# A change to a kernel

A Trainium2 kernel in raw Bass. Each change is traced through the code before it is run; then its result is given, and at the end why.

## The inputs

The reference program's inputs, by name, type and shape:

~~~text
x: float32 [4, 512, 256]
ctx_1024: float32 [4, 64, 256]
L0_attn_w_q: float32 [256, 256]
L0_attn_w_k: float32 [256, 256]
L0_attn_w_v: float32 [256, 256]
L0_attn_w_o: float32 [256, 256]
L0_xattn_wq: float32 [256, 256]
L0_xattn_bq: float32 [256]
L0_xattn_wk: float32 [256, 256]
L0_xattn_bk: float32 [256]
L0_xattn_wv: float32 [256, 256]
L0_xattn_bv: float32 [256]
L0_xattn_wo: float32 [256, 256]
L0_xattn_bo: float32 [256]
L0_ffn_router_w: float32 [8, 256]
L0_ffn_w1: float32 [8, 1024, 256]
L0_ffn_w2: float32 [8, 256, 1024]
~~~

## The kernel

This version passes the check below. Parts that the changes do not touch are left out, as marked.

~~~python
from contextlib import ExitStack
import concourse.bass as bass
from concourse import mybir
F32 = mybir.dt.float32
BF16 = mybir.dt.bfloat16
F32R = mybir.dt.float32r
I32 = mybir.dt.int32
U32 = mybir.dt.uint32
ALU = mybir.AluOpType
ACT = mybir.ActivationFunctionType
AX = mybir.AxisListType
P = 128
NB, S, D = 4, 512, 256
H, HD = 16, 16
SC = 64
T = NB * S
NT = T // P
QT = S // P
KD = D // P
NE, FF = 8, 1024
KF = FF // P
HG = 4
NU = H // HG
VW = 32
# ... lines 25 to 41 left out
HB = H // 2
NHB = 2 * NB
NUN = NB * NU
KBUF = 4
# ... lines 46 to 50 left out
def ring_order():
    order = [("q", 0), ("k", 0), ("q", 1), ("k", 1), ("v", 0, 0), ("v", 0, 1), ("q", 2), ("k", 2),
             ("v", 1, 0), ("v", 1, 1), ("q", 3), ("k", 3)]
    for w in range(NUN):
        for k in range(MT):
# ... lines 56 to 58 left out
            if k == QK_AT and w - 2 in K_IN:
                order.append(("k", K_IN[w - 2]))
            if k == V_AT and w - 2 in V_IN:
                order.append(("v",) + V_IN[w - 2])
            if w > 0 and k == (FIRST_TURN_AT if w == 1 else TURN_AT):
                order.append(("turn", w - 1))
# ... lines 65 to 71 stand in the diff
def decoder_layer(nc, x, xT, ctxT, wqT, wkT, wvT, woT, xwq, xbq, xwk, xbk, xwv, xbv, xwo, xbo,
                  rwT, w1T, w2T, out):
    ctx = ExitStack()
    KB = 1024
    BASE = 16512
    R_CONST = BASE
    R_Q = R_CONST + 11 * KB + 768
    R_K = R_Q + 64 * KB
    R_V = R_K + 64 * KB
    R_O = R_V + 16 * KB
    R_P = R_O + 32 * KB
    R_END = R_P + 20 * KB
    assert R_END <= nc.sbuf_usable_end, (R_END, nc.sbuf_usable_end)
    place = {}
    def sb(name, cols, dt, region, rows=P):
        width = cols * (2 if dt == BF16 else 4)
        at = place.get(region, region)
        place[region] = at + (width + 31) // 32 * 32
        return nc.alloc_sbuf_tensor_at(name, [rows, cols], dt, offset=at)
# ... lines 91 to 98 left out
    ahead = sb("ahead", 3, F32, R_CONST)
# ... lines 100 to 142 left out
    place[W_REG] = W_REG
# ... lines 144 to 151 left out
    place[R_Q] = R_Q + 48 * KB
    xTb = [sb(f"xTb{b}", KD * S, F32, R_Q) for b in range(NB)]
    assert place[R_Q] <= R_K
    oT = sb("oT", NB * NU * S, F32, R_O)
    probs = [sb(f"probs{i}", S, F32, R_P) for i in range(8)]
    vu = [sb(f"vu{i}", QT * HG * VW, F32, R_P) for i in range(2)]
    wn = D * KD
    place[R_V] = R_V
    xr = sb("xr", NT * D, F32, R_V)
# ... lines 161 to 177 stand in the diff
    KW = NB * HB * SC
    place[R_K] = R_K
    for e in range(2, NE):
        place[R_Q + 8 * KB * e] = R_Q + 8 * KB * e
    k2h = [sb(f"k2h{m}", KW, F32R, R_K) for m in range(KD)]
    k2l = [sb("k2l0", KW, F32R, R_K), at_expert(5, "k2l1", KW, F32R)]
# ... lines 184 to 200 stand in the diff
    mres2 = sb("mres2", H * QT, F32, R_P)
    m32 = sb("m32", QT * MAXW, BF16, R_P)
    mT2 = sb("mT2", S, BF16, R_P, MAXW)
    assert place[R_P] <= R_END
    Y_REG = R_K + 48 * KB
# ... lines 206 to 220 left out
    place[R_Q] = R_Q
    wexp = sb("wexp", NE * EW, F32, R_Q)
    place[R_O] = R_O
# ... lines 224 to 236 left out
    ps = ctx.enter_context(nc.psum_tensor("ps", [P, 8, 512], F32))
# ... lines 238 to 249 left out
    s_k2h = sem("k2_high_blocks_ready")
    s_k2l = sem("k2_low_blocks_ready")
# ... lines 252 to 268 left out
    s_xn = sem("x_normed")
    s_tp3 = sem("x_turned")
    s_xTs = sem("x_turned_copied")
    s_q2 = sem("q2_proj_ready")
    s_q2t = sem("q2_ready")
    s_qh = sem("q2_high_ready")
    s_ql = sem("q2_low_ready")
    s_m2r = sem("max2_scores_ready")
    s_m2f = sem("max2_scores_used")
# ... lines 278 to 280 left out
    s_m2c = sem("max2_copied")
    s_e2 = sem("scores2_ready")
    s_exp2 = sem("probs2_ready")
    s_pv2 = sem("pv2_done")
    s_oev2 = sem("o2_ready")
# ... lines 286 to 290 left out
    s_rt = sem("routing_step")
# ... lines 292 to 341 left out
    LG_STEP, SEL_STEP, POS_STEP, RT = 2, 17, 18, 21
# ... lines 343 to 351 left out
    def k_cols(w, h):
        return (w * HG + h) % (KBUF * HB) * S
# ... lines 354 to 360 stand in the diff
        part = parts[hb % 2][qk]
        engine.tensor_tensor(part[:, 2 * S:3 * S], tmp[hb % 2][qk][:, :], part[:, S:2 * S],
                             ALU.subtract).then_inc(s_p3[hb % 2], 1)
    @block.sync
    def _(sp):
# ... lines 366 to 383 left out
        def load_stacks(hb):
# ... lines 385 to 392 left out
            at = hb * HB * S
# ... lines 394 to 397 left out
            at = hb % KBUF * HB * S
# ... lines 399 to 428 left out
        def load_residual(b):
            sp.wait_ge(s_vu, 2 + NU * (b + 1))
# ... lines 431 to 434 left out
        sp.wait_ge(s_pv, (NB - 1) * NU * QT)
# ... lines 436 to 447 left out
        def load_expert(e):
            sp.dma_start(wexp[:, ds(e * EW, KF * D)].rearrange("p (k n) -> p k n", k=KF),
                         w2T[ds(e, 1)].rearrange("e (k p) n -> p (e k) n", p=P)).then_inc(s_we, 16)
        x_v = xr[:, :].rearrange("p (n d) -> p n d", d=D)
        def store_x2(b):
            sp.wait_ge(s_xn, tiles_of(1, b) + QT)
            for k, dst in enumerate((x2d, acc)):
# ... lines 455 to 469 stand in the diff
                sp.wait_ge(s_mm1, t - 1)
            sp.dma_start(w1c[j % 2][:, :].rearrange("p (k f) -> p k f", k=KD),
# ... lines 472 to 506 left out
    def _(pool):
# ... lines 508 to 510 left out
        pool.memset(ahead[:, 0:1], 0.0).then_inc(s_oev, 1)
        pool.memset(ahead[:, 1:2], 0.0)
        pool.memset(ahead[:, 2:3], 0.0).then_inc(s_mrow[1], 16)
# ... lines 514 to 547 left out
        def max_parts(w):
# ... lines 549 to 554 left out
            pool.tensor_tensor(rs[:, :], mx[:, :], out3[:, 0, :], ALU.subtract).then_inc(s_msplit, 1)
# ... lines 556 to 558 left out
            pool.tensor_tensor(out3[:, 2, :], rs[:, :], out3[:, 1, :], ALU.subtract).then_inc(s_m3, 1)
# ... lines 560 to 585 left out
        for m, step, n, start in ((first_row, T, NE, 0), (steps, P, CAP, 0), (numbers, 1, NSLOT, 0), (falling, -1, NE, NE), (steps1, P, CAP, P)):
# ... lines 587 to 617 left out
        def k2_blocks(out, part, m):
            pool.tensor_tensor(out[:, :].rearrange("p (b h k) -> p b h k", h=HB, k=SC),
                               part[:, m * NB * SC:(m + 1) * NB * SC].rearrange("p (b k) -> p b k", k=SC).unsqueeze(2)
                               .to_broadcast([P, NB, HB, SC]),
                               mine[:, :].unsqueeze(1).unsqueeze(3).to_broadcast([P, NB, HB, SC]), ALU.mult).then_inc(s_k2l, 1)
        for m in range(KD):
            k2_blocks(k2l[m], k2tl, m)
        def rstd_of(ph, b):
            e = E_AT[ph, b]
            pool.wait_ge(s_ve, 2 * e + 2)
            pool.tensor_tensor(rstd[ph][:, :], ve[ph][:, :], halves[:, 0:QT], ALU.pow).then_inc(s_pow, 1)
            pool.wait_ge(s_pow, e + 1)
            pool.tensor_tensor(nmr[ph][:, :], nm[ph][:, :], rstd[ph][:, :], ALU.mult).then_inc(s_rstd, 1)
        def add_bias(b):
# ... lines 632 to 656 stand in the diff
            return (NB - 1) * S if t < EARLY else T
# ... lines 658 to 660 left out
        def gather(t):
            for group, (lo, hi) in enumerate(META_GROUPS):
                if t == lo:
                    pool.wait_ge(s_mt[group], 16 * (hi - lo))
            if t >= 2:
                pool.wait_ge(s_tpx, t - 1)
            pool.indirect_dma_start(xt[t % 2][:, :], None, x2d[0:known(t), :],
                                    bass.IndirectOffsetOnAxis(slot_meta(t, 0).bitcast(U32), 0),
                                    **checked(t)).then_inc(s_g[t % 2], 16)
# ... lines 670 to 678 left out
            pool.memset(xt[i][:, :], 0.0).then_inc(s_xt0, 1)
# ... lines 680 to 689 stand in the diff
                    pool.wait_ge(s_x2l[k], 16)
# ... lines 691 to 696 stand in the diff
            pool.tensor_tensor(frs[:, sl], fve[:, sl], halves[:, 0:QT], ALU.pow).then_inc(s_fr, 1)
# ... lines 698 to 700 left out
    def _(act):
# ... lines 702 to 707 left out
        def part2(hb, qk):
            act.wait_ge(s_mfree, ready("qk"[qk], hb))
            act.activation(parts[hb % 2][qk][:, S:2 * S], tmp[hb % 2][qk][:, :], ACT.Copy).then_inc(s_p2, 1)
        def copy_o2(ph, b, t):
            n = tiles_of(ph, b) + t
            act.wait_ge(s_tp2, n + 1)
            act.activation(o2[n % 2][:, :], ps[:, 2, 0:D], ACT.Copy).then_inc(s_o2, 1)
        FIRST_O2 = {9: 0, 11: 1, 13: 2, 15: 3}
        def exps(u):
            for n in range(HG * QT):
# ... lines 718 to 729 left out
                if u == NUN - 1 and n in FIRST_O2:
                    copy_o2(0, 0, FIRST_O2[n])
# ... lines 732 to 735 left out
                part2(hb, qk)
        for u in range(NUN):
            exps(u)
        def copy_xT(ph, b, pair):
            act.wait_ge(s_tp3, 2 * E_AT[ph, b] + pair + 1)
            if ph == 0:
                act.wait_ge(s_q2, KD * b)
            else:
                act.wait_ge(s_lg, b)
            act.activation(xTs[ph][:, :].rearrange("p (k t) -> p k t", k=KD)[:, :, 2 * P * pair:2 * P * (pair + 1)],
                           ps[:, 4, :].rearrange("p (k t) -> p k t", k=KD), ACT.Copy).then_inc(s_xTs, 1)
        def normalise(ph, b):
            act.wait_ge(s_rstd, E_AT[ph, b] + 1)
            for t in range(QT):
                n = QT * b + t
                act.activation(xr[:, n * D:(n + 1) * D], ybuf[ph][t][:, :], ACT.Identity, bias=nmr[ph][:, t:t + 1],
                               scale=rstd[ph][:, t:t + 1]).then_inc(s_xn, 1)
        def q2_out(b, m):
            act.wait_ge(s_q2, KD * b + m + 1)
            act.wait_ge(s_ql, b)
            act.activation(q2t[:, m * S:(m + 1) * S], ps[:, ring2(m), :], ACT.Identity, bias=bq4_s[:, m:m + 1],
# ... lines 757 to 763 stand in the diff
                act.wait_ge(s_pv2, NU * (b - 1) + p // 2 + 1)
            act.activation(probs2[p][:, :], ps[:, ring2(p), :], ACT.Exp).then_inc(s_exp2, 1)
        def o2_out(b, g):
            act.wait_ge(s_pv2, NU * b + g + 1)
            act.activation(oT[:, (NU * b + g) * S:(NU * b + g + 1) * S], ps[:, 7, :], ACT.Copy).then_inc(s_oev2, 1)
        def router_exp(b):
            act.wait_ge(s_rt, RT * b + LG_STEP)
            act.activation(pr[:, :], lg[:, :], ACT.Exp).then_inc(s_rx, 1)
        act.wait_ge(s_bq4, 1)
        act.wait_ge(s_k2l, KD)
        act.wait_ge(s_k2h, KD)
# ... lines 775 to 805 stand in the diff
            if x is not None:
                exp2(x, 4)
                exp2(x, 5)
                o2_out(x, 1)
            if e2 is not None:
                copy_o2(1, e2, 3)
            if x is not None:
# ... lines 813 to 840 stand in the diff
                copy_xtT(4 * i + j + 2, j + 2)
        for t in range(NSLOT // 4 * 4, NSLOT):
            if t + 1 < NSLOT:
                gelu(t + 1, t + 1)
            if t + 2 < NSLOT:
                copy_xtT(t + 2, t + 2)
# ... lines 847 to 851 left out
    def _(dve):
        def rest_of_part1(hb, qk):
# ... lines 854 to 856 left out
            dve.scalar_tensor_tensor(
                out=tmp[hb % 2][qk][:, :], in0=ps[:, ring_bank("qk"[qk], hb), :],
                scalar=SCALE if qk == 0 else 1.0, in1=parts[hb % 2][qk][:, 0:S],
                op0=ALU.mult, op1=ALU.subtract).then_inc(s_mfree, 1)
# ... lines 861 to 908 left out
        def context_v():
            dve.wait_ge(s_c, 1)
            dve.wait_ge(s_late, 16 * 11)
            dve.tensor_tensor(v2all[:, :].rearrange("p (b n) -> p b n", b=NB), bank(0, 2).rearrange("p (b n) -> p b n", b=NB),
                              bv_s[:, :].unsqueeze(1).to_broadcast([P, NB, D]), ALU.add).then_inc(s_v2, 1)
            dve.tensor_scalar(bq4_s[:, :], bq_s[:, :], SCALE, None, ALU.mult).then_inc(s_bq4, 1)
        def context_k():
# ... lines 916 to 922 left out
            dve.tensor_tensor(k2tl[:, :], k2t[:, :], k2th[:, :], ALU.subtract).then_inc(s_k2p, 1)
        def k2_high_blocks(m):
            dve.wait_ge(s_fill, FILLED)
            dve.tensor_tensor(k2h[m][:, :].rearrange("p (b h k) -> p b h k", h=HB, k=SC),
                              k2th[:, m * NB * SC:(m + 1) * NB * SC].rearrange("p (b k) -> p b k", k=SC).unsqueeze(2)
                              .to_broadcast([P, NB, HB, SC]),
                              mine[:, :].unsqueeze(1).unsqueeze(3).to_broadcast([P, NB, HB, SC]), ALU.mult).then_inc(s_k2h, 1)
# ... lines 930 to 940 left out
        def norm_o(ph, b, t):
            n = tiles_of(ph, b) + t
            o_v = ps[:, 0, :].rearrange("p (h c) -> p h c", c=VW)
            dve.wait_ge(s_tp1, n + 1)
            dve.reciprocal(rec[n % 2][:, :].unsqueeze(2), o_v[:, :, HD:HD + 1]).then_inc(s_rec, 1)
            dve.wait_ge(s_rec, n + 1)
            dve.tensor_tensor(osb[n % 2][:, :].rearrange("p (h d) -> p h d", d=HD), o_v[:, :, 0:HD],
                              rec[n % 2][:, :].unsqueeze(2).to_broadcast([P, H, HD]), ALU.mult).then_inc(s_on, 1)
        def add_residual(ph, b, t):
            n, row = tiles_of(ph, b) + t, QT * b + t
            dve.wait_ge(s_op, n + 1)
            if t == 0:
                dve.wait_ge(*((s_xb, b + 1) if ph == 1 else (s_xr[b], 16)))
                if b > 0:
                    dve.wait_ge(s_xn, tiles_of(ph, b - 1) + QT)
            dve.tensor_tensor(ybuf[ph][t][:, :], ps[:, 3, 0:D], xr[:, row * D:(row + 1) * D],
                              ALU.add).then_inc(s_y, 1)
            dve.wait_ge(s_y, n + 1)
            dve.bn_stats(bst[ph][t][:, :], ybuf[ph][t][:, :]).then_inc(s_bn, 1)
# ... lines 960 to 966 left out
        def first_end():
# ... lines 968 to 970 left out
            for t in range(2):
                norm_o(0, 0, 2 + t)
                add_residual(0, 0, t)
            k2_high_blocks(1)
            for t in range(2, QT):
                add_residual(0, 0, t)
        for u in range(NUN):
# ... lines 978 to 984 stand in the diff
            dve.tensor_reduce(nmx2[:, t * H + m * HB:t * H + (m + 1) * HB], ps[:, ring2(i), :].rearrange("p (h k) -> p h k", k=SC),
                              AX.X, ALU.max, negate=True).then_inc(s_m2f, 1)
        def max2_parts(b):
            dve.wait_ge(s_m2f, NP * (b + 1))
            dve.wait_ge(s_m2t, b)
            out3 = m32[:, :].rearrange("p (a r) -> p a r", r=3)
            dve.tensor_copy(out3[:, :, 0], nmx2[:, :]).then_inc(s_m2s, 1)
            dve.wait_ge(s_m2s, 3 * b + 1)
            dve.tensor_tensor(mres2[:, :], nmx2[:, :], out3[:, :, 0], ALU.subtract).then_inc(s_m2s, 1)
            dve.wait_ge(s_m2s, 3 * b + 2)
            dve.tensor_copy(out3[:, :, 1], mres2[:, :]).then_inc(s_m2s, 1)
            dve.wait_ge(s_m2s, 3 * b + 3)
            dve.tensor_tensor(out3[:, :, 2], mres2[:, :], out3[:, :, 1], ALU.subtract).then_inc(s_m2p, 1)
# ... lines 998 to 1004 stand in the diff
            return v.unsqueeze(2).to_broadcast([P, QT, NE])
# ... lines 1006 to 1010 left out
        def step(ins):
            done[0] += 1
            ins.then_inc(s_rt, 1)
            dve.wait_ge(s_rt, done[0])
        def router_logits(b):
            assert done[0] == RT * b
            dve.wait_ge(s_lg, b + 1)
            logits = ps[:, router_bank(b), 0:QT * NE].rearrange("p (t e) -> p t e", e=NE)
            step(dve.tensor_reduce(rmx[:, :], logits, AX.X, ALU.max, negate=True))
            step(dve.tensor_tensor(v3(lg), logits, over_experts(rmx[:, :]), ALU.add))
            assert done[0] == RT * b + LG_STEP
        def probabilities(b):
            dve.wait_ge(s_rx, b + 1)
            step(dve.tensor_reduce(rsum[:, :], v3(pr), AX.X, ALU.add))
            step(dve.reciprocal(rsum[:, :], rsum[:, :]))
            step(dve.tensor_tensor(v3(pr), v3(pr), over_experts(rsum[:, :]), ALU.mult))
        def choose(b, k):
            weight = meta[k][:, :].rearrange("p (n c) -> p n c", c=2)[:, QT * b:QT * (b + 1), 1]
            step(dve.tensor_reduce(weight, v3(pr), AX.X, ALU.max))
            step(dve.tensor_tensor(v3(same), v3(pr), over_experts(weight), ALU.is_equal))
            step(dve.tensor_tensor(v3(same), v3(same), over_tiles(falling[:, :]), ALU.mult))
            step(dve.tensor_reduce(first[:, :], v3(same), AX.X, ALU.max))
            step(dve.tensor_tensor(choice(k), over_tiles(falling[:, :]), over_experts(first[:, :]), ALU.is_equal))
        def second_choice(b):
            step(dve.scalar_tensor_tensor(out=v3(pr), in0=choice(0), scalar=-2.0, in1=v3(pr), op0=ALU.mult, op1=ALU.add))
            choose(b, 1)
            step(dve.tensor_tensor(v3(sel), choice(0), choice(1), ALU.add))
            assert done[0] == RT * b + SEL_STEP
        def slots(b):
# ... lines 1040 to 1080 left out
        def plan_early():
# ... lines 1082 to 1092 left out
        def plan_rest():
# ... lines 1094 to 1098 left out
            plan_step(dve.tensor_tensor(room[:, :], ntile[:, :], done_early[:, 0:NE], ALU.subtract))
            tiles_before(room[:, :])
            plan_step(dve.tensor_scalar(spare[:, :], ntile[:, :], -1.0, float(CAP), ALU.mult, ALU.add))
# ... lines 1102 to 1119 stand in the diff
                row_max2(x, 4)
# ... lines 1121 to 1127 stand in the diff
                row_max2(x, 6)
                row_max2(x, 7)
# ... lines 1130 to 1136 stand in the diff
                norm_o(1, e2, 0)
            if x is not None:
                max2_T(x)
            if r is not None:
                choose(r, 0)
            if e2 is not None:
# ... lines 1143 to 1145 left out
            if e2 is not None:
                norm_o(1, e2, 2)
                add_residual(1, e2, 0)
            if r is not None:
                slots(r)
# ... lines 1151 to 1166 stand in the diff
                dve.wait_ge(s_sc, 16 * (t - 1))
            dve.tensor_scalar(yw[t % 2][:, :], ps[:, 4 + t % 2, 0:D], slot_meta(t, 1), None, ALU.mult).then_inc(s_yw, 1)
        for group, (lo, hi) in enumerate(META_GROUPS):
# ... lines 1170 to 1175 stand in the diff
            dve.wait_ge(s_fin[b], 16)
            for n in tiles:
# ... lines 1178 to 1190 left out
    def _(pe):
# ... lines 1192 to 1205 left out
        def project(hb, qk):
# ... lines 1207 to 1212 left out
            for k in range(KD):
                mm = pe.matmul(ps[:, ring_bank("qk"[qk], hb), :],
                               (wq_p, wk_p)[qk][:, k * D + m * P:k * D + (m + 1) * P],
                               xTb[b][:, k * S:(k + 1) * S], start=(k == 0), stop=(k == KD - 1))
            mm.then_inc(s_mready, 1)
        def project_v(b, i):
# ... lines 1219 to 1221 left out
            for half in range(2):
                for k in range(KD):
                    t = k * S + (2 * i + half) * P
                    mm = pe.matmul(ps[:, ring_bank("v", b, i), half * D:(half + 1) * D], xTb[b][:, t:t + P],
                                   wv_s[:, k * D:(k + 1) * D], start=(k == 0), stop=(k == KD - 1))
            mm.then_inc(s_mready, 1)
# ... lines 1228 to 1256 left out
        def pv(u, kt):
# ... lines 1258 to 1261 left out
            for h in range(HG):
                mm = pe.matmul(ps[VW * h:VW * (h + 1), 7, :],
                               vu[u % 2][:, (kt * HG + h) * VW:(kt * HG + h + 1) * VW],
                               probs[(kt % 2) * HG + h][:, :], start=(kt == 0), stop=(kt == QT - 1))
            mm.then_inc(s_pv, 1)
        def turn_o(ph, b, t):
# ... lines 1268 to 1270 left out
            pe.wait_ge(*((s_oev, NU * (b + 1) + 1) if ph == 0 else (s_oev2, NU * (b + 1))))
            for g in range(NU):
                at = (b * NU + g) * S + t * P
                mm = pe.transpose(ps[:, 0, g * P:(g + 1) * P], oT[:, at:at + P], identf[:, :])
            mm.then_inc(s_tp1, 1)
        def turn_back(ph, b, t):
# ... lines 1277 to 1279 left out
            for k in range(KD):
                mm = pe.transpose(ps[:, 2, k * P:(k + 1) * P], osb[n % 2][:, k * P:(k + 1) * P], identf[:, :])
            mm.then_inc(s_tp2, 1)
        def out_proj(ph, b, t):
# ... lines 1284 to 1287 left out
            for k in range(KD):
                mm = pe.matmul(ps[:, 3, 0:D], o2[n % 2][:, k * P:(k + 1) * P],
                               (wo_s, xwo_s)[ph][:, k * D:(k + 1) * D], start=(k == 0), stop=(k == KD - 1))
            mm.then_inc(s_op, 1)
        def end_step(ph, b, step):
            if 1 <= step <= QT:
                turn_back(ph, b, step - 1)
            if step < QT:
                turn_o(ph, b, step)
            if step >= 2:
                out_proj(ph, b, step - 2)
        HALVES = (3, 4, 3, 3, 3)
        FIRST_END = {5: 0, 7: 1, 9: 2, 11: 3, 13: 4, 15: 5}
        def unit(u):
            w, at, turned = u + 2, 0, False
# ... lines 1303 to 1327 left out
        def context_v():
            pe.wait_ge(s_late, 16 * 11)
            pe.wait_ge(s_mfree, ready("turn", NUN - 1))
            for i in range(2):
                for b in range(NB):
                    for k in range(KD):
                        mm = pe.matmul(ps[i * SC:(i + 1) * SC, b // 2, (b % 2) * D:(b % 2 + 1) * D],
                                       ctx_s[:, k * NB * SC + b * SC:k * NB * SC + (b + 1) * SC],
                                       xwv_s[:, k * D:(k + 1) * D], start=(k == 0), stop=(k == KD - 1))
            mm.then_inc(s_c, 1)
        def context_k():
            for m in range(KD):
                for k in range(KD):
                    mm = pe.matmul(ps[:, 2, m * NB * SC:(m + 1) * NB * SC], xwk_s[:, k * D + m * P:k * D + (m + 1) * P],
                                   ctx_s[:, k * NB * SC:(k + 1) * NB * SC], start=(k == 0), stop=(k == KD - 1))
            mm.then_inc(s_c, 1)
        for u in range(NUN):
            unit(u)
        def turn_x(ph, b, pair):
            e = E_AT[ph, b]
            pe.wait_ge(s_xn, QT * e + 2 * pair + 2)
            pe.wait_ge(s_xTs, 2 * e + pair)
            for i in range(2):
                n = QT * b + 2 * pair + i
                for k in range(KD):
                    mm = pe.transpose(ps[:, 4, k * 2 * P + i * P:k * 2 * P + (i + 1) * P],
                                      xr[:, n * D + k * P:n * D + (k + 1) * P], identf[:, :])
# ... lines 1355 to 1361 stand in the diff
            mm.then_inc(s_q2, 1)
        def max2_tile(b, i):
            t, m = i // KD, i % KD
            pe.wait_ge(s_ql, b + 1)
# ... lines 1366 to 1387 stand in the diff
            pe.matmul(ps[:, ring2(p), :], pick[:, p * P:(p + 1) * P], mT2[:, :], start=False, stop=True).then_inc(s_e2, 1)
        def pv2(b, g):
            pe.wait_ge(s_exp2, NP * b + 2 * g + 2)
            pe.wait_ge(s_oev2, NU * b + g)
            for i in range(2):
                p = 2 * g + i
                mm = pe.matmul(ps[2 * VW * i:2 * VW * (i + 1), 7, :],
                               v2bd[:, (b * NP + p) * 2 * VW:(b * NP + p + 1) * 2 * VW], probs2[p][:, :], start=True, stop=True)
            mm.then_inc(s_pv2, 1)
        def logits(b, tiles):
# ... lines 1398 to 1405 stand in the diff
                                   rw_s[:, k * NE:(k + 1) * NE], start=(k == 0), stop=(k == KD - 1))
            mm.then_inc(s_lg, 1)
        def positions(b):
            pe.wait_ge(s_rt, RT * b + SEL_STEP)
            at = 64
            pe.matmul(ps[:, router_bank(b), at:at + QT * NE], ltri[:, :], sel[:, :], start=True, stop=False)
            for t in range(QT - 1):
                pe.matmul(ps[:, router_bank(b), at + (t + 1) * NE:at + QT * NE].rearrange("p (t e) -> p t e", e=NE), onesb[:, :],
                          sel[:, t * NE:(t + 1) * NE].unsqueeze(1).to_broadcast([P, QT - 1 - t, NE]), start=False, stop=False)
            pe.matmul(ps[:, router_bank(b), at:at + QT * NE].rearrange("p (t e) -> p t e", e=NE), onesb[:, :],
                      base[:, :].unsqueeze(1).to_broadcast([P, QT, NE]), start=False, stop=True).then_inc(s_pos, 1)
        pe.wait_ge(s_fill, FILLED)
        pe.wait_ge(s_k2h, KD)
# ... lines 1419 to 1427 stand in the diff
                    end_step(1, e2, step)
            if r is not None:
                turn_x(1, r, 0)
                turn_x(1, r, 1)
            e1_step(0)
            if x is not None:
                max2_tile(x, 0)
                max2_tile(x, 1)
            e1_step(1)
# ... lines 1437 to 1445 stand in the diff
            e1_step(3)
# ... lines 1447 to 1453 stand in the diff
                max2_turn(x)
            e2_step(1)
            if x is not None:
                exp2_tile(x, 0)
                exp2_tile(x, 1)
            e2_step(2)
# ... lines 1460 to 1469 stand in the diff
            e2_step(3)
            if x is not None:
# ... lines 1472 to 1499 stand in the diff
                pe.wait_ge(s_xtT, t)
            for k in range(KD):
                mm = pe.transpose(ps[:, 6, k * P:(k + 1) * P], xt[j % 2][:, k * P:(k + 1) * P], identf[:, :])
            mm.then_inc(s_tpx, 1)
        def hidden(t, j, turn):
# ... lines 1505 to 1508 left out
            for f in range(KF):
                for k in range(KD):
                    mm = pe.matmul(ps[:, 2 * (j % 2) + f // 4, f % 4 * P:(f % 4 + 1) * P],
                                   w1c[j % 2][:, k * FF + f * P:k * FF + (f + 1) * P], xtT[j % 2][:, k * P:(k + 1) * P],
                                   start=(k == 0), stop=(k == KD - 1))
            mm.then_inc(s_mm1, 1)
        def expert_out(t, j):
# ... lines 1516 to 1519 left out
            for f in range(KF):
                mm = pe.matmul(ps[:, 4 + j % 2, 0:D], hidT[j % 2][:, f * P:(f + 1) * P],
                               wexp[:, ds(e * EW + f * D, D)], start=(f == 0), stop=(f == KF - 1))
            mm.then_inc(s_mm2, 1)
        def tile(t, j, i):
            last = isinstance(t, int)
            if not (last and t + 1 >= NSLOT):
                hidden(t + 1, j + 1, 2 * i + (j + 1) // 2)
            if not (last and t + 2 >= NSLOT):
                turn_tile(t + 2, j, 2 * i + j // 2 + 1)
            expert_out(t, j)
# ... lines 1531 to 1547 stand in the diff
                tile(4 * i + j, j, i)
# ... lines 1549 to 1579 left out
~~~

## The check

Each version is built for the chip and then run in the instruction-level simulator with its race detector on. The run must end, and the outputs must be finite and agree with the reference within bounds. A version can fail by a data race, a semaphore race, a deadlock, NaN or inf, wrong values, a read of memory that it has not written, or a refusal by the build. The simulator fills memory that was never written with NaN and refuses most reads of bytes that still belong to an earlier tile.

## Change 1, to the kernel above

~~~diff
--- before.py
+++ after.py
@@ -65,7 +65,7 @@
     return order + [("turn", NUN - 1)]
 NP = H // 2
 MAXW = 3 * H
-E_ORDER = ((0, 0), (0, 1), (0, 2), (1, 0), (0, 3), (1, 1), (1, 2), (1, 3))
+E_ORDER = tuple((ph, b) for ph in range(2) for b in range(4))
 E_AT = {part: n for n, part in enumerate(E_ORDER)}
 NE_TILES = 2 * NT
 RING = {use: n for n, use in enumerate(ring_order())}
@@ -161,17 +161,22 @@
     LATE = R_K + 32 * KB
     place[LATE] = LATE
     wo_s = sb("wo_s", wn, F32, LATE)
-    xwk_s = sb("xwk_s", wn, F32, LATE)
-    xwv_s = sb("xwv_s", wn, F32, LATE)
-    ctx_s = sb("ctx_s", wn, F32, LATE)
     xwq_s = sb("xwq_s", wn, F32, LATE)
     xwo_s = sb("xwo_s", wn, F32, LATE)
-    bv_s = sb("bv_s", D, F32, LATE)
     bo_s = sb("bo_s", D, F32, LATE)
     rw_s = sb("rw_s", KD * NE, F32, LATE)
     bq_s = sb("bq_s", KD, F32, LATE)
     bk_s = sb("bk_s", KD, F32, LATE)
     bq4_s = sb("bq4_s", KD, F32, LATE)
+    kept = place[LATE]
+    xwk_s = sb("xwk_s", wn, F32, LATE)
+    xwv_s = sb("xwv_s", wn, F32, LATE)
+    ctx_s = sb("ctx_s", wn, F32, LATE)
+    bv_s = sb("bv_s", D, F32, LATE)
+    assert place[LATE] <= R_K + 48 * KB
+    place[LATE] = kept
+    ybuf2 = [sb(f"ybuf2_{i}", D, F32, LATE) for i in range(QT)]
+    xTs2 = sb("xTs2", KD * S, F32, LATE)
     assert place[LATE] <= R_K + 48 * KB
     def at_expert(e, name, cols, dt, rows=P):
         return sb(name, cols, dt, R_Q + 8 * KB * e, rows)
@@ -184,17 +189,12 @@
     v2bd = at_expert(2, "v2bd", NB * NP * 2 * VW, F32)
     v2all = at_expert(3, "v2all", NB * D, F32)
     q2t = at_expert(3, "q2t", KD * S, F32)
-    qh = [at_expert(6, "qh0", KD * S, F32R)]
-    ql = [at_expert(6, "ql0", KD * S, F32R)]
-    ybuf2 = [sb(f"ybuf2_{i}", D, F32, R_K) for i in range(QT)]
-    xTs2 = sb("xTs2", KD * S, F32, R_K)
+    qh = sb("qh", KD * S, F32R, R_K)
+    ql = sb("ql", KD * S, F32R, R_K)
     assert place[R_K] <= LATE
     k2t = at_expert(4, "k2t", KD * NB * SC, F32)
     k2th = at_expert(4, "k2th", KD * NB * SC, F32R)
     k2tl = at_expert(4, "k2tl", KD * NB * SC, F32R)
-    place[R_Q + 8 * KB * 4] = R_Q + 8 * KB * 4
-    qh.append(at_expert(4, "qh1", KD * S, F32R))
-    ql.append(at_expert(4, "ql1", KD * S, F32R))
     place[R_P] = R_P
     probs2 = [sb(f"probs2_{i}", S, F32, R_P) for i in range(NP)]
     nmx2 = sb("nmx2", H * QT, F32, R_P)
@@ -354,7 +354,7 @@
     def tiles_of(ph, b):
         return QT * E_AT[ph, b]
     def router_bank(b):
-        return 1 if b < NB - 2 else 7
+        return 1 if b < NB - 1 else 7
     def ring2(i):
         return 6 - i % 2
     def third_part(engine, hb, qk):
@@ -455,15 +455,17 @@
                 sp.dma_start(dst.rearrange("(n p) d -> p n d", p=P)[:, QT * b:QT * (b + 1), :],
                              x_v[:, QT * b:QT * (b + 1), :]).then_inc((s_x2, s_x2l)[b == NB - 1][k], 16)
         sp.wait_ge(s_pv, NUN * QT)
-        for e in (0, 1, 7):
+        for e in (0, 1, 6, 7):
             load_expert(e)
+        sp.wait_ge(s_k2h, KD)
+        sp.wait_ge(s_k2l, KD)
+        load_expert(4)
         store_x2(0)
         store_x2(1)
         sp.wait_ge(s_pv2, NU * NB)
-        load_expert(2)
+        for e in (2, 3, 5):
+            load_expert(e)
         store_x2(2)
-        for e in range(3, 7):
-            load_expert(e)
         def load_w1(t, j):
             e = sp.value_load(plan[0][0:1, ds(t, 1)], min_val=0, max_val=NE - 1)
             if not (isinstance(t, int) and t < 2):
@@ -632,25 +634,27 @@
             pool.wait_ge(s_tp3, 2 * E_AT[0, b] + 2)
             v = xr[:, b * QT * D:(b + 1) * QT * D].rearrange("p (t n) -> p t n", t=QT)
             pool.tensor_tensor(v, v, bo_s[:, :].unsqueeze(1).to_broadcast([P, QT, D]), ALU.add).then_inc(s_xb, 1)
-        def scatter_metas(b):
+        def scatter_metas(b, choices=(0, 1)):
             pool.wait_ge(s_slot, b + 1)
-            for k in range(2):
+            for k in choices:
                 for t in range(QT):
                     pool.indirect_dma_start(metas, bass.IndirectOffsetOnAxis(slot[b % 2][:, k * QT + t:k * QT + t + 1], 0),
                                             meta[k][:, 2 * (QT * b + t):2 * (QT * b + t + 1)], None).then_inc(s_disp[b % 2], 16)
         pool.wait_ge(s_late, 16 * 11)
         pool.wait_ge(s_padded, 16)
-        for n in range(NB + 3):
-            if n < NB:
-                rstd_of(0, n)
-                add_bias(n)
-            if 0 <= n - 2 < NB - 1:
+        rstd_of(0, 0)
+        for n in range(NB):
+            add_bias(n)
+            if n + 1 < NB:
+                rstd_of(0, n + 1)
+            if n >= 2:
                 rstd_of(1, n - 2)
-            if 0 <= n - 3 < NB - 1:
+            if n >= 3:
                 scatter_metas(n - 3)
-            if n == NB + 1:
-                rstd_of(1, NB - 1)
-                break
+        rstd_of(1, 2)
+        scatter_metas(1)
+        scatter_metas(2)
+        rstd_of(1, 3)
         nothing, last_row = pool.alloc_register("nothing"), pool.alloc_register("last_row")
         pool.reg_mov(nothing, 0)
         def known(t):
@@ -680,10 +684,8 @@
         pool.wait_ge(s_xt0, 2)
         pool.wait_ge(s_x2[0], 16 * (NB - 1))
         pool.wait_ge(s_x2[1], 16 * (NB - 1))
-        for t in range(2):
+        for t in range(3):
             gather(t)
-        scatter_metas(NB - 1)
-        gather(2)
         for t in range(NSLOT):
             if t + 3 == EARLY:
                 for k in range(2):
@@ -691,6 +693,8 @@
             if t + 3 < NSLOT:
                 gather(t + 3)
             scatter(t)
+            if 1 <= t <= 2:
+                scatter_metas(NB - 1, (t - 1,))
         for b in range(NB):
             sl = slice(QT * b, QT * (b + 1))
             pool.wait_ge(s_fv, 2 * (b + 1))
@@ -757,7 +761,7 @@
                            scale=SCALE).then_inc(s_q2t, 1)
         def q2_high(b):
             act.wait_ge(s_q2t, KD * (b + 1))
-            act.activation(qh[b % 2][:, :], q2t[:, :], ACT.Copy).then_inc(s_qh, 1)
+            act.activation(qh[:, :], q2t[:, :], ACT.Copy).then_inc(s_qh, 1)
         def exp2(b, p):
             act.wait_ge(s_e2, NP * b + p + 1)
             if b > 0:
@@ -775,31 +779,34 @@
         act.wait_ge(s_v2bd, 2)
         act.wait_ge(s_pv, NUN * QT)
         def stage(n):
-            e1, x, e2, r = (n - k if 0 <= n - k < NB else None for k in range(4))
+            e1, x, e2, r = (n - k if 0 <= n - k < NB else None for k in (-1, 1, 2, 3))
             if r is not None:
                 copy_xT(1, r, 0)
                 copy_xT(1, r, 1)
-            if e1 is not None and n > 0:
-                for t in range(QT):
-                    copy_o2(0, e1, t)
+            normalise(0, n)
+            if e1 is not None:
+                copy_o2(0, e1, 0)
+                copy_o2(0, e1, 1)
+            copy_xT(0, n, 0)
+            copy_xT(0, n, 1)
+            if e1 is not None:
+                copy_o2(0, e1, 2)
             if r is not None:
                 router_exp(r)
+            if e1 is not None:
+                copy_o2(0, e1, 3)
+            q2_out(n, 0)
+            q2_out(n, 1)
             if e2 is not None:
                 copy_o2(1, e2, 0)
             if x is not None:
                 exp2(x, 0)
                 exp2(x, 1)
-            if e1 is not None:
-                normalise(0, e1)
             if e2 is not None:
                 copy_o2(1, e2, 1)
             if x is not None:
                 exp2(x, 2)
                 exp2(x, 3)
-            if e1 is not None:
-                copy_xT(0, e1, 0)
-                copy_xT(0, e1, 1)
-            if x is not None:
                 o2_out(x, 0)
             if e2 is not None:
                 copy_o2(1, e2, 2)
@@ -813,28 +820,56 @@
                 exp2(x, 6)
                 exp2(x, 7)
                 o2_out(x, 2)
-            if e1 is not None:
-                q2_out(e1, 0)
-                q2_out(e1, 1)
-                q2_high(e1)
+            q2_high(n)
             if x is not None:
                 o2_out(x, 3)
             if e2 is not None:
                 normalise(1, e2)
-        for n in range(NB + 3):
+        for n in range(NB):
             stage(n)
-        act.activation(ahead[:, 2:3], ahead[:, 1:2], ACT.Gelu)
+        def last_cross():
+            copy_xT(1, 1, 0)
+            copy_xT(1, 1, 1)
+            copy_o2(1, 2, 0)
+            copy_o2(1, 2, 1)
+            copy_o2(1, 2, 2)
+            router_exp(1)
+            copy_o2(1, 2, 3)
+            exp2(3, 0)
+            exp2(3, 1)
+            normalise(1, 2)
+            exp2(3, 2)
+            exp2(3, 3)
+            copy_xT(1, 2, 0)
+            copy_xT(1, 2, 1)
+            o2_out(3, 0)
+            exp2(3, 4)
+            exp2(3, 5)
+            o2_out(3, 1)
+            exp2(3, 6)
+            exp2(3, 7)
+            o2_out(3, 2)
+            router_exp(2)
+            o2_out(3, 3)
+        last_cross()
+        for t in range(QT):
+            copy_o2(1, 3, t)
+        normalise(1, 3)
         def copy_xtT(t, j):
             act.wait_ge(s_tpx, t + 1)
             act.activation(xtT[j % 2][:, :], ps[:, 6, 0:D], ACT.Copy).then_inc(s_xtT, 1)
+        copy_xtT(0, 0)
+        copy_xT(1, 3, 0)
+        copy_xT(1, 3, 1)
+        copy_xtT(1, 1)
+        router_exp(3)
+        act.activation(ahead[:, 2:3], ahead[:, 1:2], ACT.Gelu)
         def gelu(t, j):
             act.wait_ge(s_mm1, t + 1)
             if not (isinstance(t, int) and t < 2):
                 act.wait_ge(s_mm2, t - 1)
             act.activation(hidT[j % 2][:, :], bank(2 * (j % 2), 2), ACT.Gelu).then_inc(s_h, 1)
-        copy_xtT(0, 0)
         gelu(0, 0)
-        copy_xtT(1, 1)
         with act.Fori(0, NSLOT // 4) as i:
             for j in range(4):
                 gelu(4 * i + j + 1, j + 1)
@@ -978,7 +1013,7 @@
             unit(u)
         def q2_low(b):
             dve.wait_ge(s_qh, b + 1)
-            dve.tensor_tensor(ql[b % 2][:, :], q2t[:, :], qh[b % 2][:, :], ALU.subtract).then_inc(s_ql, 1)
+            dve.tensor_tensor(ql[:, :], q2t[:, :], qh[:, :], ALU.subtract).then_inc(s_ql, 1)
         def row_max2(b, i):
             t, m = i // KD, i % KD
             dve.wait_ge(s_m2r, NP * b + i + 1)
@@ -998,7 +1033,7 @@
         def max2_T(b):
             dve.wait_ge(s_m2t, b + 1)
             dve.wait_ge(s_exp2, NP * b)
-            dve.tensor_copy(mT2[:, :], ps[:, 5, :].bitcast(BF16)[0:MAXW, 0:S]).then_inc(s_m2c, 1)
+            dve.tensor_copy(mT2[:, :], ps[:, 7, :].bitcast(BF16)[0:MAXW, 0:S]).then_inc(s_m2c, 1)
         def v3(t):
             return t[:, :].rearrange("p (t e) -> p t e", e=NE)
         def over_experts(v):
@@ -1102,18 +1137,18 @@
             plan_step(dve.tensor_tensor(spare[:, :], spare[:, :], done_early[:, 1:NE + 1], ALU.add))
             slot_plan(EARLY, NSLOT, done_early[:, 0:1])
         def stage(n):
-            e1, x, e2, r = (n - k if 0 <= n - k < NB else None for k in range(4))
-            if e1 is not None and n > 0:
+            e1, x, e2, r = (n - k if 0 <= n - k < NB else None for k in (-1, 1, 2, 3))
+            if e1 is not None:
                 norm_o(0, e1, 0)
             if x is not None:
                 row_max2(x, 0)
                 row_max2(x, 1)
-            if e1 is not None and n > 0:
+            if e1 is not None:
                 norm_o(0, e1, 1)
             if x is not None:
                 row_max2(x, 2)
                 row_max2(x, 3)
-            if e1 is not None and n > 0:
+            if e1 is not None:
                 norm_o(0, e1, 2)
                 add_residual(0, e1, 0)
             if x is not None:
@@ -1121,7 +1156,7 @@
                 row_max2(x, 5)
             if r is not None:
                 router_logits(r)
-            if e1 is not None and n > 0:
+            if e1 is not None:
                 norm_o(0, e1, 3)
                 add_residual(0, e1, 1)
             if x is not None:
@@ -1130,7 +1165,7 @@
                 max2_parts(x)
             if r is not None:
                 probabilities(r)
-            if e1 is not None and n > 0:
+            if e1 is not None:
                 add_residual(0, e1, 2)
                 add_residual(0, e1, 3)
             if e2 is not None:
@@ -1151,16 +1186,56 @@
             if e2 is not None:
                 norm_o(1, e2, 3)
                 add_residual(1, e2, 1)
-            if r == NB - 2:
-                plan_early()
-            if e2 is not None:
                 add_residual(1, e2, 2)
                 add_residual(1, e2, 3)
-            if e1 is not None:
-                q2_low(e1)
-        for n in range(NB + 3):
+            q2_low(n)
+        for n in range(NB):
             stage(n)
-        plan_rest()
+        def last_cross():
+            norm_o(1, 2, 0)
+            row_max2(3, 0)
+            row_max2(3, 1)
+            norm_o(1, 2, 1)
+            row_max2(3, 2)
+            row_max2(3, 3)
+            router_logits(1)
+            norm_o(1, 2, 2)
+            add_residual(1, 2, 0)
+            row_max2(3, 4)
+            row_max2(3, 5)
+            probabilities(1)
+            norm_o(1, 2, 3)
+            add_residual(1, 2, 1)
+            row_max2(3, 6)
+            row_max2(3, 7)
+            max2_parts(3)
+            choose(1, 0)
+            add_residual(1, 2, 2)
+            add_residual(1, 2, 3)
+            max2_T(3)
+            second_choice(1)
+            slots(1)
+            router_logits(2)
+            probabilities(2)
+            choose(2, 0)
+            second_choice(2)
+        def last_end():
+            norm_o(1, 3, 0)
+            slots(2)
+            norm_o(1, 3, 1)
+            plan_early()
+            norm_o(1, 3, 2)
+            add_residual(1, 3, 0)
+            norm_o(1, 3, 3)
+            for t in range(1, QT):
+                add_residual(1, 3, t)
+        last_cross()
+        last_end()
+        router_logits(3)
+        probabilities(3)
+        choose(3, 0)
+        second_choice(3)
+        slots(3)
         def weigh(t):
             dve.wait_ge(s_mm2, t + 1)
             if t >= 2:
@@ -1170,6 +1245,8 @@
             dve.wait_ge(s_mt[group], 16 * (hi - lo))
             for t in range(lo, hi):
                 weigh(t)
+                if t == 1:
+                    plan_rest()
         for b in range(NB):
             tiles = range(QT * b, QT * (b + 1))
             sl = slice(QT * b, QT * (b + 1))
@@ -1355,7 +1432,10 @@
             mm.then_inc(s_tp3, 1)
         def q2_proj(b, m):
             pe.wait_ge(s_xTs, 2 * E_AT[0, b] + 2)
-            pe.wait_ge(s_exp2, max(NP * b - 1 + m, 0))
+            if b > 0:
+                pe.wait_ge(s_m2f, NP * (b - 1) + 7 + m)
+            if b > 1:
+                pe.wait_ge(s_exp2, NP * (b - 1))
             for k in range(KD):
                 mm = pe.matmul(ps[:, ring2(m), :], xwq_s[:, k * D + m * P:k * D + (m + 1) * P],
                                xTs[0][:, k * S:(k + 1) * S], start=(k == 0), stop=(k == KD - 1))
@@ -1366,22 +1446,25 @@
             if i >= 2:
                 pe.wait_ge(s_m2f, NP * b + i - 1)
             at, keys = m * S + t * P, slice(b * HB * SC, (b + 1) * HB * SC)
-            high, low = qh[b % 2][:, at:at + P], ql[b % 2][:, at:at + P]
+            high, low = qh[:, at:at + P], ql[:, at:at + P]
             pe.matmul(ps[:, ring2(i), :], high, k2h[m][:, keys], start=True, stop=False)
             pe.matmul(ps[:, ring2(i), :], high, k2l[m][:, keys], start=False, stop=False)
             pe.matmul(ps[:, ring2(i), :], low, k2h[m][:, keys], start=False, stop=True).then_inc(s_m2r, 1)
         def max2_turn(b):
             pe.wait_ge(s_m2p, b + 1)
+            pe.wait_ge(s_oev2, NU * b)
             for t in range(QT):
-                mm = pe.transpose(ps[:, 5, :].bitcast(BF16)[0:MAXW, t * P:(t + 1) * P], m32[:, t * MAXW:(t + 1) * MAXW],
+                mm = pe.transpose(ps[:, 7, :].bitcast(BF16)[0:MAXW, t * P:(t + 1) * P], m32[:, t * MAXW:(t + 1) * MAXW],
                                   identb[:, :])
             mm.then_inc(s_m2t, 1)
         def exp2_tile(b, p):
             pe.wait_ge(s_m2c, b + 1)
+            if b + 1 < NB:
+                pe.wait_ge(s_q2t, KD * (b + 2))
             if p >= 2:
                 pe.wait_ge(s_exp2, NP * b + p - 1)
             m, at = p // NU, b * HB * SC + p % NU * P
-            high, low = qh[b % 2][:, m * S:(m + 1) * S], ql[b % 2][:, m * S:(m + 1) * S]
+            high, low = qh[:, m * S:(m + 1) * S], ql[:, m * S:(m + 1) * S]
             pe.matmul(ps[:, ring2(p), :], k2h[m][:, at:at + P], high, start=True, stop=False)
             pe.matmul(ps[:, ring2(p), :], k2h[m][:, at:at + P], low, start=False, stop=False)
             pe.matmul(ps[:, ring2(p), :], k2l[m][:, at:at + P], high, start=False, stop=False)
@@ -1398,8 +1481,6 @@
             pe.wait_ge(s_xTs, 2 * E_AT[1, b] + 2)
             if b > 0:
                 pe.wait_ge(s_rt, RT * (b - 1) + POS_STEP)
-            if b == NB - 2:
-                pe.wait_ge(s_oev2, NU * NB)
             for t in tiles:
                 for k in range(KD):
                     mm = pe.matmul(ps[:, router_bank(b), t * NE:(t + 1) * NE], xTs[1][:, k * S + t * P:k * S + (t + 1) * P],
@@ -1419,9 +1500,9 @@
         pe.wait_ge(s_k2l, KD)
         pe.wait_ge(s_v2bd, 2)
         def stage(n):
-            e1, x, e2, r = (n - k if 0 <= n - k < NB else None for k in range(4))
+            e1, x, e2, r = (n - k if 0 <= n - k < NB else None for k in (-1, 1, 2, 3))
             def e1_step(step):
-                if e1 is not None and n > 0:
+                if e1 is not None:
                     end_step(0, e1, step)
             def e2_step(step):
                 if e2 is not None:
@@ -1437,9 +1518,11 @@
             if x is not None:
                 max2_tile(x, 2)
                 max2_tile(x, 3)
+            turn_x(0, n, 0)
+            e1_step(2)
+            turn_x(0, n, 1)
             if r is not None:
                 logits(r, range(QT))
-            e1_step(2)
             if x is not None:
                 max2_tile(x, 4)
                 max2_tile(x, 5)
@@ -1447,7 +1530,9 @@
             if x is not None:
                 max2_tile(x, 6)
                 max2_tile(x, 7)
+            q2_proj(n, 0)
             e1_step(4)
+            q2_proj(n, 1)
             e1_step(5)
             e2_step(0)
             if x is not None:
@@ -1460,10 +1545,6 @@
             if x is not None:
                 exp2_tile(x, 2)
                 exp2_tile(x, 3)
-            if e1 is not None:
-                turn_x(0, e1, 0)
-                turn_x(0, e1, 1)
-            if x is not None:
                 pv2(x, 0)
             if r is not None:
                 positions(r)
@@ -1472,28 +1553,61 @@
                 exp2_tile(x, 4)
                 exp2_tile(x, 5)
                 pv2(x, 1)
-            if r == NB - 2:
-                count(r, 6, 0)
             e2_step(4)
             if x is not None:
                 exp2_tile(x, 6)
                 exp2_tile(x, 7)
                 pv2(x, 2)
-            if e1 is not None:
-                q2_proj(e1, 0)
             e2_step(5)
-            if e1 is not None:
-                q2_proj(e1, 1)
             if x is not None:
                 pv2(x, 3)
+        def last_cross():
+            turn_x(1, 1, 0)
+            turn_x(1, 1, 1)
+            end_step(1, 2, 0)
+            max2_tile(3, 0)
+            max2_tile(3, 1)
+            end_step(1, 2, 1)
+            max2_tile(3, 2)
+            max2_tile(3, 3)
+            logits(1, range(QT))
+            end_step(1, 2, 2)
+            max2_tile(3, 4)
+            max2_tile(3, 5)
+            end_step(1, 2, 3)
+            max2_tile(3, 6)
+            max2_tile(3, 7)
+            end_step(1, 2, 4)
+            end_step(1, 2, 5)
+            max2_turn(3)
+            exp2_tile(3, 0)
+            exp2_tile(3, 1)
+            positions(1)
+            exp2_tile(3, 2)
+            exp2_tile(3, 3)
+            turn_x(1, 2, 0)
+            pv2(3, 0)
+            turn_x(1, 2, 1)
+            exp2_tile(3, 4)
+            exp2_tile(3, 5)
+            pv2(3, 1)
+            exp2_tile(3, 6)
+            logits(2, range(QT))
+            exp2_tile(3, 7)
+            pv2(3, 2)
+            pv2(3, 3)
         def count(b, at, col):
             pe.wait_ge(s_rt, RT * (b + 1))
             pe.matmul(ps[:, at, col:col + NE], onesb[:, :], base[:, :], start=True, stop=True).then_inc(s_cnt, 1)
-        for n in range(NB + 2):
+        for n in range(NB):
             stage(n)
-        for pair in range(2):
-            turn_x(1, NB - 1, pair)
-        logits(NB - 1, range(QT))
+        last_cross()
+        end_step(1, 3, 0)
+        positions(2)
+        end_step(1, 3, 1)
+        count(2, 6, 0)
+        for step in range(2, QT + 2):
+            end_step(1, 3, step)
         def turn_tile(t, j, turn):
             pe.wait_ge(s_g[j % 2], 16 * (turn + 1))
             if not (isinstance(t, int) and t == 0):
@@ -1531,17 +1645,22 @@
         pe.wait_ge(s_planned, 1)
         pe.wait_ge(s_y, NE_TILES)
         pe.wait_ge(s_o2, NE_TILES)
+        turn_tile(0, 0, 0)
+        turn_x(1, 3, 0)
+        turn_x(1, 3, 1)
+        pe.wait_ge(s_rt, RT * (NB - 1))
+        hidden(0, 0, 0)
+        turn_tile(1, 1, 0)
+        logits(3, range(QT))
+        hidden(1, 1, 0)
         pe.wait_ge(s_xTs, 2 * len(E_ORDER))
-        turn_tile(0, 0, 0)
-        hidden(0, 0, 0)
-        positions(NB - 1)
-        turn_tile(1, 1, 0)
-        hidden(1, 1, 0)
-        count(NB - 1, 7, 128)
-        turn_tile(2, 0, 1)
         pe.wait_ge(s_we, 16 * NE)
         expert_out(0, 0)
-        for j in range(1, 4):
+        turn_tile(2, 0, 1)
+        positions(3)
+        tile(1, 1, 0)
+        count(3, 7, 128)
+        for j in range(2, 4):
             tile(j, j, 0)
         with pe.Fori(1, EARLY // 4) as i:
             for j in range(4):
~~~

### Trace

1. The hunks in order.
- `E_ORDER` becomes (0,0) (0,1) (0,2) (0,3) (1,0) (1,1) (1,2) (1,3). `E_AT` follows, so the waits on `s_xn`, `s_xTs`, `s_tp3`, `s_rstd`, `s_tp1`, `s_op` and `s_y` for (0,3) and (1,0) move.
- LATE overlays `ybuf2_*` and `xTs2` on `xwk_s`, `xwv_s`, `ctx_s`, `bv_s`. `qh` and `ql` become single buffers in R_K.
- `router_bank`: bank 1 for b<3, bank 7 for b=3.
- sync: experts 6 and 4 load earlier, 2, 3 and 5 after `s_pv2`.
- pool: new order of `rstd_of`, `add_bias`, `scatter_metas`; the last metas are split by choice.
- act, dve, pe: `stage` uses offsets (-1,1,2,3), runs for n=0..3, then `last_cross` and a written tail.
- `max2_T` and `max2_turn` move from bank 5 to bank 7. `q2_proj` and `exp2_tile` get new waits. `logits` loses its `s_oev2` wait.
- The expert prologue on PE, `gelu`/`copy_xtT` on ACT and `plan_rest` on DVE move.

2. Space. KW = 4·8·64 = 2048 columns, 8192 bytes. R_K holds k2h0, k2h1, k2l0 (24576) plus `qh` and `ql` (4096 each) = 32768, exactly LATE. In LATE, `kept` is 3·2048 + 1024 + 64 + 3·32 = 7328. The first overlay adds 3·2048 + 1024, giving 14496. The second adds 4·1024 + 4096, giving 15520. Both are under 16384, so the asserts hold.

3. Could the single `qh` be overwritten while scores still read it? `q2_high(n)` follows `exp2(x, 7)` on ACT, which waited for `s_e2` = NP*x+8, so the last reader of `qh` and `ql` has completed. `q2_low` then waits `s_qh`. `q2_out(b, m)` waits `s_ql, b` before replacing `q2t`. The wait on `s_e2` closes this.

4. Banks 5 and 6. `q2_proj(1, 0)` goes to bank 6 and waits `s_m2f` >= 7, the read of tile 6. `q2_proj(1, 1)` goes to bank 5 and waits for 8. `exp2_tile(0, 0)` waits `s_q2t` >= 4, so ACT has emptied both banks by then. Ordered.

5. Bank 7. `max2_turn(b)` waits `s_oev2, NU * b`, after the previous block's four output copies. `pv2` follows exp tiles that waited for `s_m2c`. No overlap is seen there.

6. Does the order of the end steps match the new `E_ORDER`? PE stage 0 runs ends of (0,1). Stage 1 runs (0,2). Stage 2 runs (0,3) then (1,0). Stage 3 has e1 = None and runs (1,1). `last_cross` runs (1,2), then the tail runs (1,3). With (0,0) in the units this equals E_ORDER. The counters of the end pipeline (`s_tp1`, `s_tp2`, `s_o2`, `s_op`, `s_y`) agree.

7. Does the order of normalising match? ACT runs `normalise(0, n)` near the start of stage n and `normalise(1, e2)` at its end. Stages 0 to 2 give (0,0), (0,1), (0,2), (1,0). Stage 3 gives (0,3), (1,1). So (1,0) precedes (0,3), while E_AT now has E_AT[0,3]=3 and E_AT[1,0]=4. `normalise(1,0)` itself waits `s_rstd` >= 5. Pool gets there: `rstd_of(0, 3)` and `rstd_of(1, 0)` both come in its n=2 turn, after `add_bias(2)`, which needs `s_tp3` >= 6 from `turn_x(0,2)`. So `s_xn` = 16 after ACT's stage 2.

8. Does the order of turning match? PE calls `turn_x(0,0)`, `(0,1)`, `(0,2)` in stages 0 to 2. In stage 3, r = 0, and the code is first
`if r is not None: turn_x(1, r, 0); turn_x(1, r, 1)`
and only after the early score tiles `turn_x(0, n, 0)` with n=3. `turn_x` waits `s_xn, QT * e + 2 * pair + 2` and `s_xTs, 2 * e + pair`.

9. First trips. `turn_x(0,0,0)`: e=0, `s_xn`>=2, `s_xTs`>=0. `turn_x(0,0,1)`: 4 and 1. ACT's `copy_xT(0,0,0)` waits `s_tp3`>=1. This flows. Stage 2, e=2: `s_xn`>=10, `s_xTs`>=4, both supplied by stages 1 and 2. After stage 2: `s_tp3`=6, `s_xTs`=6, `s_xn`=16.

10. Stage 3, PE. `turn_x(1,0,0)`: e=4, needs `s_xn`>=18 and `s_xTs`>=8. The counters are at 16 and 6. `s_xTs` 7 and 8 are meant to come from `copy_xT(0,3,*)`, which need `turn_x(0,3,*)`, later on the same PE queue.

11. Stage 3, ACT. Its first instruction waits in `copy_xT(1, 0, 0)`: `s_tp3` >= 2*4+0+1 = 9. The value is 6, and only PE's `turn_x` raises it. `normalise(0, 3)`, which would lift `s_xn` to 20, stands behind it on ACT. Could another writer lift either count? Among printed lines, `s_xn` is raised only in `normalise` and `s_xTs` only in `copy_xT`. Engine instruction queues do not pass over a waiting earlier matmul or activation; PE's pull-ahead covers only weight loads. So PE waits for ACT and ACT waits for PE.

12. Does the old order explain this? With (1,0) at 3 and (0,3) at 4, `turn_x(1,0,0)` needed `s_xn`>=14 and `s_xTs`>=6, both met. The constants moved, while the stage still turns (1,0) before (0,3).

13. Could a race come first? `turn_x(0,3,0)`, waiting only `s_xn`>=14, could have been met by the increments of `normalise(1,0)`, but PE never reaches it. Expert 4 is loaded after `s_k2h` and `s_k2l`, the last readers of `k2th` and `k2tl`. Experts 6 and 7 cover `xTb`, whose projections precede the last `s_pv`. `ybuf2` is first written in stage 2, long after the context products. The tail hunks lie beyond the blocked point.

14. Weighing: the crossed wait in stage 3 occurs on every schedule, since its counts are fixed by program order. The version is expected to stop there, with PE at `turn_x(1,0,0)` and ACT at `copy_xT(1,0,0)`, and DVE, Pool and sync waiting behind them. No earlier fault was found in the printed lines.

Verdict before the run: it deadlocks (chance of passing: 4 in 100).

### Result

The version deadlocked.

~~~text
DeadlockException: Deadlock detected!
simulate(): machine quiescent with 16 timeline(s) still parked — deadlock:
  core 0 I-1960: parked on SemWait { wait: SyncWait { sync_type: semaphore, id: 133, ant_name: Some("x_turned"), wait_mode: sem_ge_imm, wait_value: Some(8), wait_reg: None }, receive_overhead_ns: 35 }
  core 0 I-3196: parked on SemWait { wait: SyncWait { sync_type: semaphore, id: 133, ant_name: Some("x_turned"), wait_mode: sem_ge_imm, wait_value: Some(9), wait_reg: None }, receive_overhead_ns: 4 }
  core 0 I-4405: parked on SemWait { wait: SyncWait { sync_type: semaphore, id: 139, ant_name: Some("max2_scores_ready"), wait_mode: sem_ge_imm, wait_value: Some(17), wait_reg: None }, receive_overhead_ns: 7 }
[cut]
~~~

## Trying a fix

Steps 10 and 11 found this cycle. In the cut message, `x_turned` 9 is ACT's `copy_xT(1, 0, 0)`, 8 is Pool's `add_bias(3)`, and `max2_scores_ready` 17 is DVE's `row_max2(2, 0)`. `E_ORDER` needs (0,3) normalised, turned and copied before (1,0); the end steps and `rstd_of` already keep that order.

~~~diff
--- before.py
+++ after.py
@@ -781,8 +781,6 @@
         def stage(n):
             e1, x, e2, r = (n - k if 0 <= n - k < NB else None for k in (-1, 1, 2, 3))
-            if r is not None:
-                copy_xT(1, r, 0)
-                copy_xT(1, r, 1)
-            normalise(0, n)
+            if n == 0:
+                normalise(0, 0)
             if e1 is not None:
                 copy_o2(0, e1, 0)
@@ -790,4 +788,7 @@
             copy_xT(0, n, 0)
             copy_xT(0, n, 1)
+            if r is not None:
+                copy_xT(1, r, 0)
+                copy_xT(1, r, 1)
             if e1 is not None:
                 copy_o2(0, e1, 2)
@@ -824,4 +825,6 @@
             if x is not None:
                 o2_out(x, 3)
+            if e1 is not None:
+                normalise(0, e1)
             if e2 is not None:
                 normalise(1, e2)
@@ -1508,7 +1511,4 @@
                 if e2 is not None:
                     end_step(1, e2, step)
-            if r is not None:
-                turn_x(1, r, 0)
-                turn_x(1, r, 1)
             e1_step(0)
             if x is not None:
@@ -1523,4 +1523,6 @@
             turn_x(0, n, 1)
             if r is not None:
+                turn_x(1, r, 0)
+                turn_x(1, r, 1)
                 logits(r, range(QT))
             if x is not None:
~~~

ACT now raises `s_xn` to 16 for (0,3) and to 20 for (1,0). In stage 3, PE and ACT handle (0,3) at counts 7 and 8, then (1,0) at 9 and 10, before `logits(0)`. Pool can then pass `add_bias(3)`. `normalise(0, e1)` needs only work already issued in its stage, so no new cycle appears. The main risk is a fault in the rewritten tail, which never ran, or a left-out wait. Chance of passing: 77 in 100.

The patched version passed the check.

The passing run confirms that issuing (0, 3) before (1, 0) removes the deadlock and that the rewritten tail passes too; the patched version was not run on a chip. The patch cures the fault and keeps the new `E_ORDER`. It gives up turning and copying (1, 0) at the start of stage 3, ahead of the first score tiles. No hunk was tested alone, and the printed `last_cross` and tail show no other place to mend.

## Why change 1 failed

The rule comes from the code: a threshold computed from an item's place in a table stands for that item only if the increments are issued in the table's order, and the wait never ends when an increment that it counts stands behind the wait itself. The first kernel was protected because (1, 0) stood fourth in its `E_ORDER`, so its `turn_x` and `copy_xT` asked for 14, 6 and 7 on `s_xn`, `s_xTs` and `s_tp3`. A chip would hang too (not run): the Trainium skill's page on debugging hangs names unsatisfiable semaphore waits as a cause.

The trace in hindsight. The verdict before the run was right. Steps 8 to 11 decided it, and they hold. The message confirms ACT's side; PE's side rests on the code. Step 13 raised a second weakness, that `turn_x(0, 3, 0)` at `s_xn` >= 14 could be met by `normalise(1, 0)`. In the patched version `normalise(0, 3)` comes first, so the same 14 counts rows of (0, 3). Step 13's claim that the projections precede the last `s_pv` rests partly on left-out lines. The patched version keeps the space layout and the waits on banks 5, 6 and 7, and it passed.

To carry over. When a table that turns work items into semaphore thresholds is reordered, list every counter that uses it and compare the new order with the program order of each counter's increments. Where stages process the same items in different orders, either bring the stages into one order or give them separate tables.
